# A change to a kernel

A Trainium2 kernel in raw Bass. Each change is traced through the code before it is run; then its result is given, and at the end why.

## The inputs

From the reference program:

~~~python
kernel_name = 'mk_gnn_preln_d4_gnn_r16_60fa2c'
~~~

The reference program's inputs, by name, type and shape:

~~~text
x: float32 [6250, 16]
src: int32 [206250]
dst: int32 [206250]
edge_attr_16: float32 [206250, 16]
edge_attr_8: float32 [206250, 8]
edge_type_90: int32 [206250]
L0_gnn_W1: float32 [16, 32]
L0_gnn_b1: float32 [32]
L0_gnn_W2: float32 [32, 16]
L0_gnn_b2: float32 [16]
L1_gnn_W_msg: float32 [16, 256]
L1_gnn_b_msg: float32 [256]
L1_gnn_W_attn: float32 [16, 256]
L1_gnn_b_attn: float32 [256]
L2_gnn_Ws: float32 [16, 16]
L2_gnn_Wa: float32 [1, 48]
L2_gnn_weight: float32 [30, 16, 16]
L2_gnn_w_comp: float32 [90, 30]
L3_gnn_root_w: float32 [16, 16]
L3_gnn_root_b: float32 [16]
L3_gnn_edge_w: float32 [8, 256]
L3_gnn_edge_b: float32 [256]
~~~

## The kernel

This version passes the check below. Parts that the changes do not touch are left out, as marked.

~~~python
import concourse.bass as bass
from concourse import mybir
from contextlib import ExitStack
N, E, F = 6250, 206250, 16
P = 125
C = E // P
J = N // P
R = 90
NB = 30
D8 = 8
BL = 50
NBL = C // BL
HALF = (NBL - 1) // 2
B1 = 10
NB1 = C // B1
THIRD = NB1 // 3
GROUPS = (2, 2, 2)
NG3 = len(GROUPS)
AT = sum(GROUPS)
NA = B1 - AT
SUB = 33
SUBW = C // SUB
MAXES = 2 * B1 - 1
CH = F * F
ROW = 3 * CH
AR = 36288
KX = 6 * F + 3
TW = F + 1
K9 = D8 + 1
PW = F * K9
BIG = 1e38
FAR = 1.0e6
EPS = 1e-5
NARROW = ("conv1", "conv2", "rel", "nn")
WIDTH = {"conv1": F, "conv2": F, "rel": 2 * F, "nn": F}
GROW = {"conv1": F, "conv2": F, "rel": TW, "nn": PW}
PICKED = NARROW
Q4 = 4
NODES = 5
NCH = 10
TAIL = ((0, 20), (20, 40), (40, J))
NT = len(TAIL)
QUADS = tuple(tuple((a, min(a + Q4, hi)) for a in range(lo, hi, Q4)) for lo, hi in TAIL)
TRIOS = tuple(tuple((a, min(a + 3, hi)) for a in range(lo, hi, 3)) for lo, hi in TAIL)
NQUAD = tuple(sum(len(t) for t in QUADS[:c]) for c in range(NT + 1))
NTRIO = tuple(sum(len(t) for t in TRIOS[:c]) for c in range(NT + 1))
ROOTS = ("deg", "ln1", *(f"ln2_{c}" for c in range(NT)), *(f"ln3_{n}" for n in range(NCH)),
         *(f"ln4_{c}" for c in range(NT)))
PARTS = 3
LANES = 8
TP1, TJ = 128, 49
NG = (TJ + LANES - 1) // LANES
SOLO = (NG - 1) * LANES * F
CHUNKS = {"conv1": (4, 3), "conv2": (4, 3), "rel": (3, 3), "nn": (4, 3)}
NQ = {L: sum(c) for L, c in CHUNKS.items()}
XP = {"conv1": 27, "conv2": 28, "rel": 24, "nn": 27}
NP = {L: BL - n for L, n in XP.items()}
TRI = 3
NTRI = XP["nn"] // TRI
NPAIR = XP["rel"] // 2
HC = XP["rel"] // 2
PUTS = {"conv1": 1, "conv2": 1, "rel": 2, "nn": 0}
QW = Q4 * P
FOURTH = ("conv2", "nn")
def acc_slot(L, q):
    return 3 if q == 6 and L in FOURTH else q % 3
def acc_at(L, q):
    return 1536 if acc_slot(L, q) == 3 else 2048 + acc_slot(L, q) * 512
def last_use(L, q):
    if acc_slot(L, q) == 3:
        return q - NQ[L]
    if q >= 3:
        return q - 3
    return q + 3 - NQ[L] if L in FOURTH else NQ[L] - 3 + (q - NQ[L]) % 3 - NQ[L]
def picked_cols(L, q):
    return P * min(Q4, XP[L] - Q4 * q)
def chunk_cols(L, i):
    return sum(picked_cols(L, q) for q in range(sum(CHUNKS[L][:i]), sum(CHUNKS[L][:i + 1])))
def graph_layers(nc, A, out):
    f32, i32, bf16, fp16 = mybir.dt.float32, mybir.dt.int32, mybir.dt.bfloat16, mybir.dt.float16
    ALU, ACT, AX = mybir.AluOpType, mybir.ActivationFunctionType, mybir.AxisListType
    X = AX.X
    ctx = ExitStack()
    with ctx:
        def sb(name, shape, dt=f32):
            return ctx.enter_context(nc.sbuf_tensor(name, shape, dt))
        def dram(name, shape, dt=f32):
            return nc.dram_tensor(name, shape, dt).ap()
        sems = {}
        def S(name):
            if name not in sems:
                sems[name] = ctx.enter_context(nc.semaphore(name))
            return sems[name]
        def pooled(L):
            return NP[L]
        def total(L, key):
            nq = NQ[L]
            codes = 64 if L == "rel" else 48
            return {"g0": 16 * pooled(L) * (HALF + 1), "g1": 16 * pooled(L) * HALF,
                    "r0": 16 * (HALF + 1), "r1": 16 * HALF, "run": NBL, "hg": 16, "hs": 16,
                    "ns0": 16 * (TAIL[0][1] - TAIL[0][0]), "ns1": 16 * (TAIL[1][1] - TAIL[1][0]),
                    "ns2": 16 * (TAIL[2][1] - TAIL[2][0]), "merged": 1, "tt": 1, "cs": 1, "cb": 1,
                    "code0": codes * (HALF + 1), "code1": codes * HALF, "tb": 1,
                    "oh": 2 * NBL, "acc": nq * NBL, "mk": nq * NBL,
                    "sum": nq * NBL, "put": PUTS[L] * NBL}[key]
        def upto(L, key, value):
            return value + sum(total(M, key) for M in NARROW[:NARROW.index(L)])
# ... lines 108 to 144 left out
        TB = sb("TB", [TP1, PARTS, NG * LANES * F], bf16)
        lane = sb("lane", [128, NG + 1])
        lanei = sb("lanei", [128, 2], i32)
        fold = sb("fold", [128, TW])
        foldt = sb("foldt", [F, 128])
        wt = sb("wt", [R, PARTS, CH], bf16)
        foldw = sb("foldw", [128, PW])
        w3 = sb("w3", [F, PW + F])
        carryT = sb("carryT", [128, 128])
        headb = sb("headb", [P, 2 * F])
        arena = sb("arena", [128, AR])
        def ar(a, n):
            return arena[0:P, a:a + n]
        SR = ar(22400, 2 * BL * 2 * F)
        EA = ar(25600, 2 * BL * F)
        def one_hots(L, ats):
            return [arena[:, at:at + NG * ((chunk_cols(L, i) + 1) // 2)].bitcast(bf16).rearrange("p (g c) -> p g c", g=NG)
                    for i, at in enumerate(ats)]
        def codes(L, ats):
            return [arena[:, at:at + (XP[L] * P + 1) // 2].bitcast(fp16)[:, 0:XP[L] * P] for at in ats]
        def masks(at):
            return arena[:, at:at + 4 * QW].rearrange("p (s c) -> p s c", s=4)
        GC = ar(0, 2 * BL * F).rearrange("p (s t w) -> p s t w", s=2, t=BL)
        GR = ar(0, 2 * NP["rel"] * TW).rearrange("p (s t w) -> p s t w", s=2, t=NP["rel"])
        HW = ar(900, BL * TW).rearrange("p (t w) -> p t w", t=BL)
        HS = ar(1760, 2 * XP["rel"] * TW).rearrange("p (s t w) -> p s t w", s=2, t=XP["rel"])
        TR2 = ar(4940, HC * CH)
        OT = [arena[0:R, at:at + HC * P // 2].bitcast(bf16) for at in (8012, 8762)]
        TI = [arena[:, at:at + XP["rel"] * P // 2].bitcast(fp16) for at in (30100, 31600)]
        GN = ar(0, 2 * NP["nn"] * PW).rearrange("p (s t w) -> p s t w", s=2, t=NP["nn"])
        GB = {"conv1": GC, "conv2": GC, "rel": GR, "nn": GN}
        X6 = ar(3200, BL * 50).bitcast(bf16).rearrange("p (c k) -> p c k", k=100)
        X6T = arena[0:KX, 6000:6000 + 2 * B1 * P // 2].bitcast(bf16).rearrange("p (s c) -> p s c", s=2)
        r1 = ar(14400, BL * F).rearrange("p (c f) -> p c f", f=F)
        r2 = ar(15200, BL * F).rearrange("p (c f) -> p c f", f=F)
        V = ar(2580, BL * TW)
        MR = V[:, 0:BL * F].rearrange("p (t c) -> p t c", t=BL)
        SC2 = V[:, BL * F:BL * TW]
        TM = ar(8624, XP["nn"] * PW)
        MN = ar(24000, BL * F).rearrange("p (t c) -> p t c", t=BL)
        E9 = ar(12512, 2 * BL * K9).rearrange("p (s t k) -> p s t k", s=2, k=K9)
        OH = {"conv1": one_hots("conv1", (7250, 16000)), "conv2": one_hots("conv2", (7250, 16000)),
              "rel": one_hots("rel", (9520, 14770)), "nn": one_hots("nn", (13412, 26400))}
        PI = {"conv1": codes("conv1", (27200, 28950)), "conv2": codes("conv2", (27200, 28950)),
              "rel": codes("rel", (20020, 25600)), "nn": codes("nn", (20412, 31216))}
        LI = {"conv1": codes("conv1", (30700, 32450)), "conv2": codes("conv2", (30700, 32450)),
              "rel": codes("rel", (27100, 28600)), "nn": codes("nn", (32904, 34592))}
        HT = {L: arena[:, at:at + TJ * F] for L, at in (("conv1", 1600), ("conv2", 1600), ("rel", 3440), ("nn", 8624))}
        HR = {L: arena[:, at:at + TJ * F] for L, at in (("conv1", 2400), ("conv2", 2400), ("rel", 4240), ("nn", 9424))}
        MK = {"conv1": masks(1600), "conv2": masks(1600), "rel": masks(3440), "nn": masks(6624)}
        o = 0
        XM = ar(o, 3 * B1 * CH).rearrange("p (s t c) -> p s t c", s=3, t=B1); o += 3 * B1 * CH
        XD = ar(o, 3 * B1 * 2 * CH).rearrange("p (s t c) -> p s t c", s=3, t=B1); o += 3 * B1 * 2 * CH
        GH = ar(o, 3 * B1 * F).rearrange("p (s t f) -> p s t f", s=3, t=B1); o += 3 * B1 * F
        XT = arena[0:KX, o:o + 3 * B1 * P // 2].bitcast(bf16).rearrange("p (s c) -> p s c", s=3); o += 3 * B1 * P // 2
        W6 = arena[0:KX, o:o + CH].bitcast(bf16); o += CH
        KR = ar(o, 3 * 2 * B1).rearrange("p (s t k) -> p s t k", s=3, k=2); o += 6 * B1
        neg = ar(o, P); o += P
        DC = ar(o, CH); o += CH
        SC = ar(o, 2 * CH); o += 2 * CH
        DG = ar(o, P); o += P
        PB_END = o + 3 * NA * 2 * CH
        PB = ar(o, 3 * NA * 2 * CH).rearrange("p (s t c) -> p s t c", s=3, t=NA)
        CT = arena[:, o:o + 6 * P].rearrange("p (a c) -> p a c", a=6); o += 6 * P
        YT = arena[:, o:o + 6 * 126].rearrange("p (a c) -> p a c", a=6); o += 6 * 126
        FT = arena[:, o:o + 4 * P].rearrange("p (a c) -> p a c", a=4); o += 4 * P
        CB = ar(o, ROW); o += ROW
        HG = ar(o, ROW); o += ROW
        HM = ar(o, 3 * CH).rearrange("p (a c) -> p a c", a=3); o += 3 * CH
# ... lines 214 to 218 left out
        def paired(rows, a):
            if len(rows.shape) == 3:
                rows = rows.rearrange("p t c -> p (t c)")
            return rows.rearrange("p (x a o) -> p x a o", a=2, o=F)[:, :, a, :]
        NODE = ar(0, 2 * 5 * ROW).rearrange("p (s j c) -> p s j c", s=2, j=5)
# ... lines 224 to 237 left out
        CQ = 15
# ... lines 239 to 241 left out
        TR = arena[0:P, 16800:16800 + 4 * R * TW].rearrange("p (s c) -> p s c", s=4)
        TP = arena[0:P, 0:J * (PW + F)].rearrange("p (j c) -> p j c", j=J)
        HT32 = arena[0:2 * F, 0:J * P]
        XN = ar(8000, J * 48).bitcast(bf16).rearrange("p (j k) -> p j k", k=6 * F)
        NT6 = arena[0:6 * F, 10500:10500 + J * P // 2].bitcast(bf16)
        WR6 = arena[0:6 * F, 13700:13700 + R * TW // 2].bitcast(bf16)
        WRB = arena[0:F, 14500:14500 + 3 * R * TW // 2].bitcast(bf16).rearrange("p (a c) -> p a c", a=3)
        NS = ar(20000, J * 2 * F)
        nodeT = arena[0:F, 22000:22000 + J * P]
        PS = ctx.enter_context(nc.psum_tensor("PS", [128, 4096], f32))
# ... lines 252 to 269 left out
        def nodes(t):
            return t[0:N].rearrange("(p j) f -> p (j f)", p=P)
        def edges(t):
            return t.rearrange("(p c) -> p c", p=P)
        def edges_w(t):
            return t.rearrange("(p c) f -> p (c f)", p=P)
        def flat(t):
            return t.rearrange("p j f -> p (j f)")
        ea16 = edges_w(A["edge_attr_16"])
        ea8 = edges_w(A["edge_attr_8"])
        def blocks(step, half, fori):
            step(0, 0, 0, True)
            step(1, 1, 0, True)
            with fori(1, half) as k:
                step(2 * k, 0, k, False)
                step(2 * k + 1, 1, k, False)
            step(2 * half, 0, half, False)
        def lagged(step, half, fori):
            step(0, 0, 0, True, None)
            step(1, 1, 0, True, (0, 0, 0, True))
            step(2, 0, 1, False, (1, 1, 0, True))
            with fori(1, half - 1) as k:
                step(2 * k + 1, 1, k, False, (2 * k, 0, k, False))
                step(2 * k + 2, 0, k + 1, False, (2 * k + 1, 1, k, False))
            step(2 * half - 1, 1, half - 1, False, (2 * half - 2, 0, half - 1, False))
            step(2 * half, 0, half, False, (2 * half - 1, 1, half - 1, False))
        def wide_dma(eng, to, of, sem):
            for a, b in ((0, 112), (112, P)):
                eng.dma_start(to[a:b], of[a:b]).then_inc(S(sem), 16)
        def triples(step, fori):
            for s in range(3):
                step(s, s, 0, True)
            with fori(1, THIRD) as k:
                for s in range(3):
                    step(3 * k + s, s, k, False)
        block = ctx.enter_context(nc.Block())
        @block.sync
        def _(sp):
# ... lines 308 to 346 left out
            def pick_table(L, table):
                sp.dma_start(HT[L], table.rearrange("(p j) f -> p (j f)", p=TP1)).then_inc(S("n_ht"), 16)
# ... lines 349 to 356 left out
            for k in range(D8):
                sp.dma_start(w3[:, 0:PW].rearrange("i (o k) -> i o k", k=K9)[:, :, k:k + 1],
                             A["L3_gnn_edge_w"][k, :].rearrange("(o i) -> i o", i=F).unsqueeze(2), allow_slow_non_contiguous=True).then_inc(S("l_w3"), 16)
            sp.dma_start(w3[:, 0:PW].rearrange("i (o k) -> i o k", k=K9)[:, :, D8:K9],
                         A["L3_gnn_edge_b"].rearrange("(o i) -> i o", i=F).unsqueeze(2), allow_slow_non_contiguous=True).then_inc(S("l_w3"), 16)
            sp.dma_start(w3[:, PW:PW + F], A["L3_gnn_root_w"]).then_inc(S("l_w3"), 16)
            sp.wait_ge(S("l_w3"), 16 * 10)
            for a in range(LANES):
                sp.dma_start(foldw[a * F:(a + 1) * F, :], w3[:, 0:PW]).then_inc(S("l_w3"), 16)
            def narrow(L):
                def step(b, s, k, first):
                    if L == "rel" and not first:
                        sp.wait_ge(S("n_ot"), 2 * (b - 1))
                    elif not first:
                        sp.wait_ge(S("n_mk"), upto(L, "mk", NQ[L] * (b - 1)))
                    at, n = b * (BL * P) + NP[L] * P, XP[L] * P
                    if L == "rel":
                        sp.dma_start(TI[s], d_type[bass.ds(at, n)].partition_broadcast(128)).then_inc(S(f"n_code{s}"), 16)
                    sp.dma_start(PI[L][s], d_pick[bass.ds(at, n)].partition_broadcast(128))\
                        .then_inc(S(f"n_code{s}"), 16)
                    sp.dma_start(LI[L][s][0:3 * F], d_lane[:, bass.ds(at, n)].unsqueeze(1).broadcast_to([3, F, n]))\
                        .then_inc(S(f"n_code{s}"), 16)
                    sp.dma_start(LI[L][s][3 * F:128], d_lane[0, bass.ds(at, n)].partition_broadcast(128 - 3 * F))\
                        .then_inc(S(f"n_code{s}"), 16)
                    if L == "conv1":
                        if not first:
                            sp.wait_ge(S("split"), b - 1)
                        sp.dma_start(EA[:, s * BL * F:(s + 1) * BL * F],
                                     ea16[:, bass.ds(b * (BL * F), BL * F)]).then_inc(S(f"ea_{s}"), 16)
                    if L == "nn":
                        if not first:
                            sp.wait_ge(S("n_e9"), b - 1)
                        sp.dma_start(EA[:, s * BL * D8:(s + 1) * BL * D8],
                                     ea8[:, bass.ds(b * (BL * D8), BL * D8)]).then_inc(S(f"ea_{s}"), 16)
                blocks(step, HALF, sp.Fori)
            narrow("conv1")
            for c, (lo, hi) in enumerate(TAIL):
                sp.wait_ge(S("h_conv2"), c + 1)
                sp.dma_start(nodes(d_tab["conv2"])[:, lo * F:hi * F], flat(h[:, lo:hi, :])).then_inc(S("tab_conv2"), 16)
            sp.wait_ge(S("tab_conv2"), 16 * (NT + 1))
            pick_table("conv2", d_tab["conv2"])
            narrow("conv2")
            sp.wait_ge(S("h_soft"), 1)
            for n, k in enumerate(("attn", "msg")):
                w = paired(W1F, n)
# ... lines 402 to 421 left out
            def features(b, s):
                sp.dma_start(XT[:, s, :], d_x6[:, bass.ds(b * (B1 * P), B1 * P)]).then_inc(S(f"soft_x{s}"), 16)
            def flags(b, s):
                sp.dma_start(KR[:, s], edges_w(d_kr)[:, bass.ds(b * (2 * B1), 2 * B1)].rearrange("p (t k) -> p t k", k=2))\
                    .then_inc(S(f"soft_k{s}"), 16)
            def put_sums(b, s, t, n):
                for a, table in enumerate(d_sums):
                    wide_dma(sp, edges_w(table)[:, bass.ds(b * (B1 * CH) + t * CH, n * CH)].rearrange("p (t c) -> p t c", t=n),
                             XD[:, s, t:t + n, a * CH:(a + 1) * CH], f"soft_s{s}")
            def store(b, s, done):
                sp.wait_ge(S("soft_sum"), (B1 - 2) * b + B1 // 2 - 1)
                wide_dma(sp, edges_w(d_smax)[:, bass.ds(b * (B1 * CH), B1 * CH)],
                         XM[:, s].rearrange("p t c -> p (t c)"), f"soft_s{s}")
                sp.wait_ge(S("soft_row"), b + 1)
                put_sums(b, s, 0, B1 // 2)
                sp.wait_ge(S("soft_done"), done)
                put_sums(b, s, B1 // 2, B1 // 2)
            def soft(b, s, k, first, last=False):
                if not last:
                    if not first or s >= 1:
                        sp.wait_ge(S("soft_mm"), NG3 * b)
                    features(b + 2, (s + 2) % 3)
                if not first:
                    sp.wait_ge(S("soft_done"), b - 2)
                flags(b, s)
                if not first or s == 2:
                    store(b - 2, (s + 1) % 3, b - 1)
# ... lines 449 to 475 left out
            for c, (lo, hi) in enumerate(TAIL):
                sp.wait_ge(S("h_nn"), c + 1)
                sp.dma_start(nodes(d_feat)[:, lo * F:hi * F], flat(h[:, lo:hi, :])).then_inc(S("tab_feat"), 16)
                sp.wait_ge(S("nn_rows"), c + 1)
                sp.dma_start(d_nn.rearrange("(p j) c -> p j c", p=P)[:, lo:hi, :], TP[:, lo:hi, 0:PW]).then_inc(S("tab_nn"), 16)
            sp.wait_ge(S("tab_feat"), 16 * (2 * NT + 2))
            pick_table("nn", d_feat)
# ... lines 483 to 498 left out
            def gather(dst, table, index, sem):
                gp.indirect_dma_start(out=dst, out_offset=None, in_=table,
                                      in_offset=bass.IndirectOffsetOnAxis(ap=index, axis=0)).then_inc(S(sem), 16)
            def scatter(table, index, src, sem):
                gp.indirect_dma_start(out=table, out_offset=bass.IndirectOffsetOnAxis(ap=index, axis=0), in_=src,
                                      in_offset=None, bounds_check=table.shape[0] - 1, oob_is_err=False).then_inc(S(sem), 16)
# ... lines 505 to 515 left out
            def narrow(L):
                g = GB[L]
                for b in range(NBL):
                    s = b % 2
                    if b >= 2 and L == "rel":
                        gp.wait_ge(S("n_gc"), b - 1)
                    elif b >= 2:
                        gp.wait_ge(S("n_run"), upto(L, "run", b - 1))
                    for t in range(pooled(L)):
                        gather(g[:, s, t, :], d_tab[L], index[L][:, b * BL + t:b * BL + t + 1], f"n_g{s}")
                w = WIDTH[L]
                gp.wait_ge(S("n_r0"), upto(L, "r0", 16 * (HALF + 1)))
                gp.wait_ge(S("n_r1"), upto(L, "r1", 16 * HALF))
                gather(headb[:, 0:w], d_run[L], head_pos[:, :], "n_hg")
                gp.wait_ge(S("n_merged"), upto(L, "merged", 1))
                scatter(d_run[L], head_row[:, :], headb[:, 0:w], "n_hs")
                gp.wait_ge(S("n_hs"), upto(L, "hs", 16))
                for c, (lo, hi) in enumerate(TAIL):
                    for j in range(lo, hi):
                        gather(NS[:, j * w:(j + 1) * w], d_run[L], endpos[:, j:j + 1], f"n_ns{c}")
# ... lines 536 to 573 left out
        def _(act):
            def store_runs(L):
                w = WIDTH[L]
                run = edges_w(d_run[L])
                return lambda b, s: act.dma_start(run[:, bass.ds(b * (BL * w), BL * w)],
                                                  SR[:, s * BL * w:(s + 1) * BL * w]).then_inc(S(f"n_r{s}"), 16)
            act.wait_ge(S("l_dst"), 32)
            act.dma_start(first_dst[:, :], edges(A["dst"])[:, 0:1], allow_slow_non_contiguous=True).then_inc(S("l_fd"), 16)
            def root(name, lo=0, hi=J):
                act.wait_ge(S("root_var"), ROOTS.index(name) + 1)
                act.activation(st2[:, lo:hi], st1[:, lo:hi], ACT.Sqrt).then_inc(S("root_std"), 1)
            for n in range(12):
                act.wait_ge(S("code_p"), n // 4 + 1)
                w = min(4, CQ - 4 * (n % 4)) * P
                at = n % 8 * 512
                act.activation(codeT[:, n // 4, (n % 4) * QW:(n % 4) * QW + w], PS[0:C // CQ, at:at + w], ACT.Copy)\
# ... lines 590 to 592 left out
            def put(L, b, s):
                act.wait_ge(S("n_sum"), upto(L, "sum", NQ[L] * (b + 1)))
                act.activation(GC[:, s, NP[L]:BL, :], PS[0:P, 3584:3584 + XP[L] * F].rearrange("p (t f) -> p t f", f=F),
                               ACT.Copy).then_inc(S("n_put"), 1)
            def pooled_rows(b, s, k, first):
                act.wait_ge(S(f"n_g{s}"), upto("rel", f"g{s}", 16 * NP["rel"] * (k + 1)))
                if not (first and s == 0):
                    act.wait_ge(S("n_run"), upto("rel", "run", b))
                act.activation(HW[:, 0:NP["rel"], :], GR[:, s], ACT.Copy).then_inc(S("n_gc"), 1)
            def put_half(b, s, first, c):
                act.wait_ge(S("n_sum"), upto("rel", "sum", NQ["rel"] * b + CHUNKS["rel"][0] * (c + 1)))
                if not first:
                    act.wait_ge(S("n_run"), upto("rel", "run", b - 1))
                act.activation(HS[:, s, c * HC:(c + 1) * HC, :],
                               PS[0:P, 3584 + c * HC * TW:3584 + (c + 1) * HC * TW].rearrange("p (t f) -> p t f", f=TW),
                               ACT.Copy).then_inc(S("n_put"), 1)
            def edge_rows(b, s, k, first):
                act.wait_ge(S(f"ea_{s}"), 16 * (HALF + 1 - s) + 16 * (k + 1))
                if not first:
                    act.wait_ge(S("n_run"), upto("nn", "run", b - 1))
                act.activation(E9[:, s, :, 0:D8], EA[:, s * BL * D8:(s + 1) * BL * D8].rearrange("p (t k) -> p t k", k=D8),
                               ACT.Copy).then_inc(S("n_e9"), 1)
            def x6_out(b, s, k, first, g):
                i = 5 * s + g
                act.wait_ge(S("x6_tr"), 5 * b + g + 1)
                if not first or i >= 2:
                    act.wait_ge(S(f"x6_{i % 2}"), 80 * k + 16 * (i // 2))
                bank = PS[0:KX, (i % 2) * 1024:(i % 2) * 1024 + B1 * 64].bitcast(bf16)\
                    .rearrange("p (t c) -> p t c", t=B1)
                act.activation(X6T[:, i % 2, :].rearrange("p (t c) -> p t c", t=B1), bank[:, :, 0:P],
                               ACT.Copy).then_inc(S("x6_ev"), 1)
                act.wait_ge(S("x6_ev"), 5 * b + g + 1)
                act.dma_start(d_x6[:, bass.ds(b * (BL * P) + g * (B1 * P), B1 * P)], X6T[:, i % 2, :])\
                    .then_inc(S(f"x6_{i % 2}"), 16)
            def picked(L):
                store = store_runs(L)
                x6 = L == "conv1"
                def step(b, s, k, first, last):
                    if L == "rel" and last:
# ... lines 632 to 676 left out
            def scaled(b, s, k, t):
                n = t - AT
                act.wait_ge(S("soft_am"), NA * b + n + 1)
                if n == 0:
                    act.wait_ge(S(f"soft_late_g{s}"), 16 * NA * (k + 1))
                    if not isinstance(b, int) or b >= 3:
                        act.wait_ge(S("soft_num"), 4 * (b - 2))
                bank = (4 + n % 2) * 512
                for i in range(F):
                    ins = act.activation(PB[:, s, n, 2 * F * i:2 * F * (i + 1)], PS[0:P, bank + 2 * F * i:bank + 2 * F * (i + 1)],
                                         ACT.Copy, scale=GH[:, s, t, i:i + 1])
                ins.then_inc(S("soft_ap"), 1)
            def first_rows(b, s):
                act.wait_ge(S("soft_first"), b + 1)
                act.wait_ge(S("soft_sum"), (B1 - 2) * b + 1)
                act.activation(XD[:, s, 0, :], PS[0:P, 3584:4096], ACT.Copy).then_inc(S("soft_row"), 1)
            def last_keep(b, s):
                act.activation(DG, ident[0:P, 0:P], ACT.Copy, scale=KR[:, s, B1 - 1, 1:2])
            def last_rows(b, s):
                act.wait_ge(S("soft_last"), b + 1)
                if not isinstance(b, int) or b < NB1 - 1:
                    act.wait_ge(S("soft_carry"), b + 2)
                act.activation(XD[:, s, B1 - 1, :], PS[0:P, 3072:3584], ACT.Copy).then_inc(S("soft_done"), 1)
# ... lines 700 to 759 left out
            for c, (lo, hi) in enumerate(TAIL):
# ... lines 761 to 770 left out
                act.wait_ge(S("nn_ev"), NTRIO[c + 1])
                act.activation(tmp2[:, lo:hi, :], TP[:, lo:hi, PW:PW + F], ACT.Copy).then_inc(S("nn_rows"), 1)
            picked("nn")
        @block.tensor
        def _(pe):
# ... lines 776 to 803 left out
            def carries(L, slot):
                w = WIDTH[L]
                pe.wait_ge(S("n_run"), upto(L, "run", NBL))
                tail = SR[:, slot * BL * w:(slot + 1) * BL * w].rearrange("p (t f) -> p t f", f=w)[:, BL - 1, :]
                pe.transpose(PS[0:w, 3072:3072 + P], tail, ident[0:P, 0:P]).then_inc(S("n_tt"), 1)
                pe.wait_ge(S("n_cs"), upto(L, "cs", 1))
                pe.transpose(PS[0:P, 3584:3584 + w], carryT[0:w, 0:P], ident[0:w, 0:w]).then_inc(S("n_cb"), 1)
            def node_transposes(sem, n, a, e):
                if n >= 2:
                    pe.wait_ge(S(sem + "_ev"), n - 1)
                for j in range(a, e):
                    at = (n % 2) * 512 + (j - a) * P
                    ins = pe.transpose(PS[0:F, at:at + P], h[:, j, :], ident[0:P, 0:P])
                ins.then_inc(S(sem), 1)
            def split_tr(b, s, k, first, g):
                i = 5 * s + g
                if g == 0:
                    pe.wait_ge(S("split"), b + 1)
                if not first or i >= 2:
                    pe.wait_ge(S("x6_ev"), 5 * b + g - 1)
                bank = PS[0:KX, (i % 2) * 1024:(i % 2) * 1024 + B1 * 64].bitcast(bf16)\
                    .rearrange("p (t c) -> p t c", t=B1)
                for t in range(B1):
                    ins = pe.transpose(bank[:, t, 0:P], X6[:, g * B1 + t, 0:KX], identb[0:P, 0:P])
                ins.then_inc(S("x6_tr"), 1)
            def pick(L, b, q, start):
# ... lines 830 to 834 left out
                if last_use(L, q) >= 0:
                    pe.wait_ge(S("n_mk"), upto(L, "mk", nq * b + last_use(L, q) + 1))
                elif not start:
                    pe.wait_ge(S("n_mk"), upto(L, "mk", nq * (b - 1) + nq + last_use(L, q) + 1))
                w = picked_cols(L, q)
                for g in range(NG - 1):
# ... lines 841 to 845 left out
                          OH[L][i][:, NG - 1, at:at + w], start=False, stop=True).then_inc(S("n_acc"), 1)
            def sum_lanes(L, b, q, start):
                if L == "rel" and (q == CHUNKS[L][0] or q == 0 and not start):
                    pe.wait_ge(S("n_put"), upto(L, "put", 2 * b + q // CHUNKS[L][0]))
                elif L != "nn" and q == 0 and not start:
                    pe.wait_ge(S("n_put"), upto(L, "put", b))
                pe.wait_ge(S("n_mk"), upto(L, "mk", NQ[L] * b + q + 1))
                for t in range(q * Q4, min(q * Q4 + Q4, XP[L])):
                    lanes = MK[L][:, acc_slot(L, q), t % Q4 * P:(t % Q4 + 1) * P]
                    if L == "nn":
                        u = t // TRI
                        if t % TRI == 0 and (u >= 3 or not start):
                            pe.wait_ge(S("n_pr"), NPAIR * NBL + NTRI * b + u - 2)
                        at = (u % 3) * 512 + (t % TRI) * PW
                        ins = pe.matmul(PS[0:P, at:at + PW], lanes, foldw[:, :], start=True, stop=True)
                    else:
                        w = GROW[L]
                        ins = pe.matmul(PS[0:P, 3584 + t * w:3584 + (t + 1) * w], lanes, fold[:, 0:w], start=True, stop=True)
                ins.then_inc(S("n_sum"), 1)
            def type_weights(b, j, start):
                c = int(j >= CHUNKS["rel"][0])
                if j == c * CHUNKS["rel"][0]:
                    pe.wait_ge(S("n_ot"), 2 * b + c + 1)
                for u in (2 * j, 2 * j + 1):
                    if u >= 4 or not start:
                        pe.wait_ge(S("n_pr"), NPAIR * b + u - 3)
                    for t in (2 * u, 2 * u + 1):
                        at = (u % 4) * 512 + t % 2 * CH
# ... lines 874 to 877 left out
            def picked(L):
                pe.wait_ge(S("n_tb"), upto(L, "tb", 1))
                nq = NQ[L]
                def step(b, s, k, first, last):
                    for q in range(nq):
                        pick(L, b, q, not last)
                        if q >= 2:
# ... lines 885 to 904 left out
            def hidden_out(c, a, e):
                for j in range(a, e):
                    at = 2048 + c * 512 + (j - TAIL[c][0]) * F
                    ins = pe.matmul(PS[0:P, at:at + F], HT32[:, j * P:(j + 1) * P], w2[:, :], start=True, stop=True)
                if e == TAIL[c][1]:
                    ins.then_inc(S("conv2_in"), 1)
# ... lines 911 to 928 left out
            def products(b, s, k, g):
                if g == 0:
                    pe.wait_ge(S(f"soft_x{s}"), 16 * (k + 1))
                    if not isinstance(b, int) or b > 0:
                        pe.wait_ge(S("soft_prod"), NG3 * b)
                if g == 2:
                    pe.wait_ge(S("soft_prod"), NG3 * b + 1)
                for n in range(GROUPS[g]):
                    bank, t = 2 * (g % 2) + n, 2 * g + n
                    ins = pe.matmul(PS[0:P, bank * 512:(bank + 1) * 512], XT[:, s, t * P:(t + 1) * P],
                                    W6[:, :], start=True, stop=True)
                ins.then_inc(S("soft_mm"), 1)
            def scalable(b, s, k, t):
                n = t - AT
                if n == 0:
                    pe.wait_ge(S(f"soft_x{s}"), 16 * (k + 1))
                if not isinstance(b, int) or NA * b + n >= 2:
                    pe.wait_ge(S("soft_ap"), NA * b + n - 1)
                pe.matmul(PS[0:P, (4 + n % 2) * 512:(5 + n % 2) * 512], XT[:, s, t * P:(t + 1) * P],
                          W6[:, :], start=True, stop=True).then_inc(S("soft_am"), 1)
            def first_sum(b, s):
                pe.wait_ge(S("soft_exp"), 6 * b + 6)
                pe.wait_ge(S("soft_num"), 4 * b + 1)
                bank = PS[0:P, 3584:4096]
                pe.matmul(bank, ident[0:P, 0:P], XD[:, s, 0, :], start=True, stop=False)
                pe.wait_ge(S("soft_carry"), b + 1)
                pe.matmul(bank, ident[0:P, 0:P], SC, start=False, stop=True).then_inc(S("soft_first"), 1)
            def last_sum(b, s):
                pe.wait_ge(S("soft_sum"), (B1 - 2) * (b + 1))
                bank = PS[0:P, 3072:3584]
                pe.matmul(bank, DG, XD[:, s, B1 - 2, :], start=True, stop=False)
                pe.matmul(bank, ident[0:P, 0:P], XD[:, s, B1 - 1, :], start=False, stop=True)\
                    .then_inc(S("soft_last"), 1)
            def soft(b, s, k, first, left):
# ... lines 963 to 970 left out
                for n in range(6):
                    if n == 4 and left >= 2:
                        scalable(b + 2, (s + 2) % 3, k + (s >= 1), AT)
                    if n == 4 and left >= 1:
                        products(b + 1, ahead, k1, 2)
                    pe.wait_ge(S("soft_max"), MAXES * b + min(B1 + 1 + 2 * n, MAXES))
                    if not first or 6 * s + n >= 2:
                        pe.wait_ge(S("soft_exp"), 6 * b + n - 1)
# ... lines 979 to 1063 left out
        def _(dve):
            v = nc.vector
            count = [0]
            def link(ins):
                count[0] += 1
                ins.then_inc(S("dve"), 1)
                dve.wait_ge(S("dve"), count[0])
            def bc(ap, n):
                return ap.unsqueeze(2).broadcast_to([ap.shape[0], ap.shape[1], n])
            def mid(ap, n):
                return ap.unsqueeze(1).broadcast_to([ap.shape[0], n, ap.shape[1]])
# ... lines 1075 to 1148 left out
            dve.wait_ge(S("l_w"), 16 * 11)
            v.tensor_copy(carryT[0:F, 0:P], small[0:F, 17:18].broadcast_to([F, P])).then_inc(S("wa"), 1)
            dve.wait_ge(S("gate_v"), 1)
            gv = small[0:P, 900:900 + F]
# ... lines 1153 to 1155 left out
            link(v.tensor_copy(wk[:, :].rearrange("i (r c) -> i r c", c=TW)[:, :, F],
                               PS[0:F, 512:513].broadcast_to([F, R])))
            v.tensor_copy(carryT[0:F, 0:P], small[0:F, 18:19].broadcast_to([F, P])).then_inc(S("wa"), 1)
            dve.wait_ge(S("gate_v"), 2)
            link(v.tensor_copy(gdst[:, :], PS[0:P, 1536:1536 + F]))
# ... lines 1161 to 1187 left out
            def node_rows(L):
                w = WIDTH[L]
                link(v.memset(carryT[:, 0:1], 0.0))
                dve.wait_ge(S("n_tt"), upto(L, "tt", 1))
                link(v.tensor_copy(small[0:w, 920:920 + P], PS[0:w, 3072:3072 + P]))
                v.tensor_tensor_scan(carryT[0:w, 1:P + 1], runT[0:w, :], small[0:w, 920:920 + P], 0.0,
                                     ALU.mult, ALU.add).then_inc(S("n_cs"), 1)
                dve.wait_ge(S("n_cb"), upto(L, "cb", 1))
                dve.wait_ge(S("n_hg"), upto(L, "hg", 16))
                v.tensor_tensor(headb[:, 0:w], headb[:, 0:w], PS[0:P, 3584:3584 + w], ALU.add).then_inc(S("n_merged"), 1)
            def tail_rows(L, c):
                w, (lo, hi) = WIDTH[L], TAIL[c]
                dve.wait_ge(S(f"n_ns{c}"), upto(L, f"ns{c}", 16 * (hi - lo)))
                ns = NS[:, lo * w:hi * w].rearrange("p (j c) -> p j c", j=hi - lo)
                link(v.tensor_tensor(ns, ns, bc(has[:, lo:hi], w), ALU.mult))
                return ns
# ... lines 1204 to 1210 left out
                def own_link(i):
                    n[0] += 1
                    i.then_inc(own, 1)
                    dve.wait_ge(own, 8 * b + n[0])
# ... lines 1215 to 1226 left out
            def picked(L):
# ... lines 1228 to 1230 left out
                def one_hot(b, s, k, i, lo, hi):
                    if lo == 0 and i == 0:
                        dve.wait_ge(S(f"n_code{s}"), upto(L, f"code{s}", (64 if L == "rel" else 48) * (k + 1)))
                    if lo == 0 and (not isinstance(b, int) or b > 0):
                        dve.wait_ge(S("n_acc"), upto(L, "acc", nq * (b - 1) + sum(CHUNKS[L][:i + 1])))
                    at, n = sum(CHUNKS[L][:i]) * QW, chunk_cols(L, i)
                    for c in range(lo, hi):
                        ins = v.tensor_scalar(OH[L][i][:, c, 0:n], PI[L][s][:, at:at + n], lane[:, c:c + 1], None, ALU.is_equal)
                    if hi == NG:
                        ins.then_inc(S("n_oh"), 1)
                def mask(b, s, q, start):
                    dve.wait_ge(S("n_acc"), upto(L, "acc", nq * b + q + 1))
                    if last_use(L, q) >= 0:
                        dve.wait_ge(S("n_sum"), upto(L, "sum", nq * b + last_use(L, q) + 1))
                    elif not start:
                        dve.wait_ge(S("n_sum"), upto(L, "sum", nq * (b - 1) + nq + last_use(L, q) + 1))
                    n = picked_cols(L, q)
                    v.scalar_tensor_tensor(MK[L][:, acc_slot(L, q), 0:n], LI[L][s][:, q * QW:q * QW + n], lane[:, NG:NG + 1],
                                           PS[:, acc_at(L, q):acc_at(L, q) + n],
                                           ALU.is_equal, ALU.mult).then_inc(S("n_mk"), 1)
                def scans(b, s, k, first, lo, hi):
                    if lo == 0:
                        if L in ("conv1", "conv2"):
                            dve.wait_ge(S(f"n_g{s}"), upto(L, f"g{s}", 16 * NP[L] * (k + 1)))
                            dve.wait_ge(S("n_put"), upto(L, "put", b + 1))
                        if not first or s == 1:
# ... lines 1257 to 1259 left out
                    for f in range(lo, hi):
                        if L == "nn":
                            data = MN[:, :, f]
                        elif L == "rel":
                            data = MR[:, :, f] if f < F else HW[:, :, f - F]
                        else:
                            data = GC[:, s, :, f]
                        ins = v.tensor_tensor_scan(r[:, s, :, f], keep[:, bass.ds(b * BL, BL)], data,
                                                   0.0 if first and s == 0 else r[:, 1 - s, BL - 1:BL, f],
                                                   ALU.mult, ALU.add)
                    if hi == w:
                        ins.then_inc(S("n_run"), 1)
                def product(b, s, u):
                    if u == 0:
                        dve.wait_ge(S("n_e9"), b + 1)
                    dve.wait_ge(S("n_sum"), upto(L, "sum", nq * b + (TRI * u + TRI - 1) // Q4 + 1))
                    at = (u % 3) * 512
                    v.tensor_tensor(TM[:, u * TRI * PW:(u + 1) * TRI * PW].rearrange("p (t o k) -> p t o k", t=TRI, k=K9),
                                    PS[0:P, at:at + TRI * PW].rearrange("p (t o k) -> p t o k", t=TRI, k=K9),
                                    E9[:, s, NP[L] + u * TRI:NP[L] + (u + 1) * TRI, :].unsqueeze(2).broadcast_to([P, TRI, F, K9]),
                                    ALU.mult).then_inc(S("n_pr"), 1)
                def picked_messages(b, s):
                    dve.wait_ge(S("n_pr"), NPAIR * NBL + NTRI * (b + 1))
                    v.tensor_reduce(MN[:, NP[L]:BL, :], TM.rearrange("p (t o k) -> p t o k", o=F, k=K9), X, ALU.add)\
                        .then_inc(S("n_dve"), 1)
                def weigh_rows(b, s, k):
                    n, own = NP[L], S("n_dve")
                    dve.wait_ge(S(f"n_g{s}"), upto(L, f"g{s}", 16 * n * (k + 1)))
                    rows = GN[:, s].rearrange("p t (o k) -> p t o k", k=K9)
                    v.tensor_tensor(rows, rows, E9[:, s, 0:n, :].unsqueeze(2).broadcast_to([P, n, F, K9]),
                                    ALU.mult).then_inc(own, 1)
                def pooled_messages(b, s):
                    n, own = NP[L], S("n_dve")
                    dve.wait_ge(own, 12 * NBL + 3 * b + 2)
                    rows = GN[:, s].rearrange("p t (o k) -> p t o k", k=K9)
                    v.tensor_reduce(MN[:, 0:n, :], rows, X, ALU.add).then_inc(own, 1)
                    dve.wait_ge(own, 12 * NBL + 3 * b + 3)
                def type_hot(b, s, c):
                    if c or not isinstance(b, int) or b > 0:
                        dve.wait_ge(S("n_w"), NPAIR * (b - 1) + NPAIR // 2 * (c + 1)) if not isinstance(b, int) or b > 0 else None
                    v.tensor_scalar(OT[c][:, :], TI[s][0:R, c * HC * P:(c + 1) * HC * P], lane[0:R, 0:1], None, ALU.is_equal)\
                        .then_inc(S("n_ot"), 1)
                def relate(b, s, j):
# ... lines 1303 to 1307 left out
                    for u in (2 * j, 2 * j + 1):
                        dve.wait_ge(S("n_w"), NPAIR * b + u + 1)
                        at = (u % 4) * 512
                        to = (2 * u - c * HC) * CH
                        v.tensor_tensor(TR2[:, to:to + 2 * CH].rearrange("p (t o i) -> p t o i", t=2, i=F),
                                        PS[0:P, at:at + 2 * CH].rearrange("p (t o i) -> p t o i", t=2, i=F),
                                        HS[:, s, 2 * u:2 * u + 2, 0:F].unsqueeze(2).broadcast_to([P, 2, F, F]),
                                        ALU.mult).then_inc(S("n_pr"), 1)
                def fold_inputs(b, c):
                    dve.wait_ge(S("n_pr"), NPAIR * b + NPAIR // 2 * (c + 1))
                    at = NP["rel"] + c * HC
                    v.tensor_reduce(HW[:, at:at + HC, 0:F], TR2.rearrange("p (t o i) -> p t o i", o=F, i=F), X, ALU.add)\
                        .then_inc(S("n_dve"), 1)
                def gate(b, s):
                    n, own = NP["rel"], S("n_dve")
                    dve.wait_ge(S("n_gc"), b + 1)
                    v.tensor_tensor(SC2[:, 0:n], HW[:, 0:n, F], gate_e[:, bass.ds(b * BL, n)], ALU.add)
                    v.tensor_tensor(SC2[:, n:BL], HS[:, s, :, F], gate_e[:, bass.ds(b * BL + n, BL - n)], ALU.add).then_inc(own, 1)
                    dve.wait_ge(own, 8 * NBL + 4 * b + 3)
                    v.tensor_tensor(MR, HW[:, :, 0:F], bc(SC2, F), ALU.mult).then_inc(own, 1)
                    dve.wait_ge(own, 8 * NBL + 4 * b + 4)
# ... lines 1329 to 1361 left out
                def step(b, s, k, first, last):
                    final = isinstance(b, int) and b == NBL - 1
                    mask(b, s, 0, not last)
                    if L == "nn" and last:
                        product(last[0], last[1], 6)
                    one_hot(b, s, k, 1, 0, 4)
                    if L == "nn" and last:
                        product(last[0], last[1], 7)
                    mask(b, s, 1, not last)
                    one_hot(b, s, k, 1, 4, NG)
                    if L == "nn" and last:
                        product(last[0], last[1], 8)
                    mask(b, s, 2, not last)
                    if L == "nn":
                        if last:
                            picked_messages(last[0], last[1])
                            dve.wait_ge(S("n_dve"), 12 * NBL + 3 * last[0] + 1)
                        product(b, s, 0)
                    if not final:
                        one_hot(b + 1, 1 - s, k + s, 0, 0, 4)
                    mask(b, s, 3, not last)
                    if L == "nn":
                        product(b, s, 1)
                    if not final:
                        one_hot(b + 1, 1 - s, k + s, 0, 4, NG)
                    if L == "nn":
                        product(b, s, 2)
                        product(b, s, 3)
                        if last:
                            weigh_rows(*last[0:3])
# ... lines 1392 to 1394 left out
                        mask(b, s, 5, not last)
                        product(b, s, 4)
                        if last:
                            scans(*last, 0, 8)
# ... lines 1399 to 1458 left out
            def aggregate(c):
                lo, hi = TAIL[c]
                ns, hs = tail_rows("conv1", c), h[:, lo:hi, :]
                link(v.tensor_tensor(hs, ns, hs, ALU.add))
                v.tensor_tensor(hs, hs, bc(dinv[:, lo:hi], F), ALU.mult).then_inc(S("agg1"), 1)
            def second_input(c):
                lo, hi = TAIL[c]
                dve.wait_ge(S("conv2_in"), c + 1)
                v.tensor_tensor(h[:, lo:hi, :], PS[0:P, 2048 + c * 512:2048 + c * 512 + (hi - lo) * F]
                                .rearrange("p (j f) -> p j f", f=F), bc(dinv[:, lo:hi], F), ALU.mult).then_inc(S("h_conv2"), 1)
# ... lines 1469 to 1492 left out
            def wide_row(row):
                return row.rearrange("p (i o) -> p i o", o=F)
            def top(b, s, n):
# ... lines 1496 to 1506 left out
                else:
                    t = MAXES - 1 - n
                    v.scalar_tensor_tensor(XM[:, s, t, :], XM[:, s, t + 1, :], KR[:, s, t + 1, 0:1],
                                           XM[:, s, t, :], ALU.add, ALU.max).then_inc(S("soft_max"), 1)
            def product(b, s, g):
                n, t, at = GROUPS[g], 2 * g, 2 * (g % 2) * 512
                dve.wait_ge(S("soft_mm"), NG3 * b + g + 1)
                v.tensor_tensor(XD[:, s, t:t + n, :].rearrange("p t (i c) -> p (t i) c", i=F),
                                PS[0:P, at:at + n * 512].rearrange("p (x c) -> p x c", c=2 * F),
                                bc(GH[:, s, t:t + n, :].rearrange("p t i -> p (t i)"), 2 * F),
                                ALU.mult).then_inc(S("soft_prod"), 1)
            def weigh(b, s, t, n):
                dve.wait_ge(S("soft_exp"), 6 * b + (B1 - t) // 2)
                rows = XD[:, s, t:t + n, :] if t < AT else PB[:, s, t - AT:t - AT + n, :]
                sums = XD[:, s, t:t + n, :]
                v.tensor_tensor(paired(sums, 1), paired(rows, 1), paired(sums, 0), ALU.mult).then_inc(S("soft_num"), 1)
            def carry(b, s):
                dve.wait_ge(S("soft_exp"), 6 * b + 6)
                rows = XD[:, (s + 2) % 3, B1 - 1, :]
                if not isinstance(b, int) or b > 0:
                    dve.wait_ge(S("soft_last"), b)
                    rows = PS[0:P, 3072:3584]
                v.tensor_tensor(SC.rearrange("p (i a o) -> p i a o", i=F, a=2), rows.rearrange("p (i a o) -> p i a o", i=F, a=2),
                                wide_row(DC).unsqueeze(2).broadcast_to([P, F, 2, F]), ALU.mult).then_inc(S("soft_carry"), 1)
            def row_sum(b, s, t):
                to, last = XD[:, s, t, :], XD[:, s, t - 1, :]
                if t == 1:
                    dve.wait_ge(S("soft_first"), b + 1)
                    last = PS[0:P, 3584:4096]
                else:
                    if t in (2, 4, 6):
                        dve.wait_ge(S("soft_num"), 4 * b + t // 2 + 1)
                    dve.wait_ge(S("soft_sum"), (B1 - 2) * b + t - 1)
                v.scalar_tensor_tensor(to, last, KR[:, s, t, 1:2], to, ALU.mult, ALU.add).then_inc(S("soft_sum"), 1)
            def first_product(b, s, k):
                dve.wait_ge(S(f"soft_g{s}"), 16 * AT * (k + 1))
                if not isinstance(b, int) or b >= 3:
                    dve.wait_ge(S(f"soft_s{s}"), 160 * k)
                product(b, s, 0)
            def late_sums(b, s):
                weigh(b, s, 0, 2)
                carry(b, s)
                row_sum(b, s, 1)
                weigh(b, s, 2, 2)
                row_sum(b, s, 2)
                row_sum(b, s, 3)
                weigh(b, s, 4, 2)
                weigh(b, s, AT, NA)
                for t in range(4, B1 - 1):
                    row_sum(b, s, t)
            def first_block():
                dve.wait_ge(S("soft_k0"), 16)
                first_product(0, 0, 0)
                top(0, 0, 0)
                product(0, 0, 1)
                top(0, 0, 1)
                product(0, 0, 2)
                for n in range(2, MAXES):
                    top(0, 0, n)
                first_product(1, 1, 0)
# ... lines 1567 to 1695 left out
_OUTS = [((N, F), 'float32')]
def kernel(**inputs):
# ... lines 1698 to 1703 left out
    for name in sorted(inputs):
        a = _np.ascontiguousarray(inputs[name])
        arrays[f"in_{name}"] = a
        args[name] = nc.dram_tensor(f"in_{name}", a.shape, _mybir.dt.from_np(a.dtype), kind="ExternalInput").ap()
    out = nc.dram_tensor("out_0", _OUTS[0][0], _mybir.dt.float32, kind="ExternalOutput").ap()
# ... lines 1709 to 1712 left out
~~~

## The check

Each version is built for the chip and then run in the instruction-level simulator with its race detector on. The run must end, and the outputs must be finite and agree with the reference within bounds. A version can fail by a data race, a semaphore race, a deadlock, NaN or inf, wrong values, a read of memory that it has not written, or a refusal by the build. The simulator fills memory that was never written with NaN and refuses most reads of bytes that still belong to an earlier tile. The race detector takes semaphore waits and drains, with what follows from them, as order. Queue order serves between TensorE's matmuls and transposes, except in the row-tile case below; on another engine it does not order a compute instruction's write after an earlier compute instruction's read, whatever the distance. It also counts as data races, when nothing orders them, two engines on one PSUM bank and 32-partition quadrant, reads included; two matmuls from different row tiles of one tiling mode into one bank and quadrant; and two Pool instructions in which different Q7 cores both read or both write the same 16 partitions, the cores being counted from each operand's start partition. A wait on an engine's compute instruction covers its earlier compute instructions. Most reads of SBUF or PSUM bytes last written under another tensor's name are refused, padding included.

## Change 1, to the kernel above

~~~diff
--- before.py
+++ after.py
@@ -53,10 +53,10 @@
 SOLO = (NG - 1) * LANES * F
 CHUNKS = {"conv1": (4, 3), "conv2": (4, 3), "rel": (3, 3), "nn": (4, 3)}
 NQ = {L: sum(c) for L, c in CHUNKS.items()}
-XP = {"conv1": 27, "conv2": 28, "rel": 24, "nn": 27}
+XP = {"conv1": 28, "conv2": 28, "rel": 24, "nn": 28}
 NP = {L: BL - n for L, n in XP.items()}
 TRI = 3
-NTRI = XP["nn"] // TRI
+NTRI = (XP["nn"] + TRI - 1) // TRI
 NPAIR = XP["rel"] // 2
 HC = XP["rel"] // 2
 PUTS = {"conv1": 1, "conv2": 1, "rel": 2, "nn": 0}
@@ -157,6 +157,7 @@
             return arena[0:P, a:a + n]
         SR = ar(22400, 2 * BL * 2 * F)
         EA = ar(25600, 2 * BL * F)
+        EA8 = ar(24800, 2 * BL * D8)
         def one_hots(L, ats):
             return [arena[:, at:at + NG * ((chunk_cols(L, i) + 1) // 2)].bitcast(bf16).rearrange("p (g c) -> p g c", g=NG)
                     for i, at in enumerate(ats)]
@@ -180,18 +181,18 @@
         V = ar(2580, BL * TW)
         MR = V[:, 0:BL * F].rearrange("p (t c) -> p t c", t=BL)
         SC2 = V[:, BL * F:BL * TW]
-        TM = ar(8624, XP["nn"] * PW)
+        TM = ar(8336, XP["nn"] * PW)
         MN = ar(24000, BL * F).rearrange("p (t c) -> p t c", t=BL)
-        E9 = ar(12512, 2 * BL * K9).rearrange("p (s t k) -> p s t k", s=2, k=K9)
+        E9 = ar(12368, 2 * BL * K9).rearrange("p (s t k) -> p s t k", s=2, k=K9)
         OH = {"conv1": one_hots("conv1", (7250, 16000)), "conv2": one_hots("conv2", (7250, 16000)),
-              "rel": one_hots("rel", (9520, 14770)), "nn": one_hots("nn", (13412, 26400))}
+              "rel": one_hots("rel", (9520, 14770)), "nn": one_hots("nn", (13268, 25600))}
         PI = {"conv1": codes("conv1", (27200, 28950)), "conv2": codes("conv2", (27200, 28950)),
-              "rel": codes("rel", (20020, 25600)), "nn": codes("nn", (20412, 31216))}
+              "rel": codes("rel", (20020, 25600)), "nn": codes("nn", (20268, 30850))}
         LI = {"conv1": codes("conv1", (30700, 32450)), "conv2": codes("conv2", (30700, 32450)),
-              "rel": codes("rel", (27100, 28600)), "nn": codes("nn", (32904, 34592))}
+              "rel": codes("rel", (27100, 28600)), "nn": codes("nn", (32600, 34350))}
         HT = {L: arena[:, at:at + TJ * F] for L, at in (("conv1", 1600), ("conv2", 1600), ("rel", 3440), ("nn", 8624))}
         HR = {L: arena[:, at:at + TJ * F] for L, at in (("conv1", 2400), ("conv2", 2400), ("rel", 4240), ("nn", 9424))}
-        MK = {"conv1": masks(1600), "conv2": masks(1600), "rel": masks(3440), "nn": masks(6624)}
+        MK = {"conv1": masks(1600), "conv2": masks(1600), "rel": masks(3440), "nn": masks(6336)}
         o = 0
         XM = ar(o, 3 * B1 * CH).rearrange("p (s t c) -> p s t c", s=3, t=B1); o += 3 * B1 * CH
         XD = ar(o, 3 * B1 * 2 * CH).rearrange("p (s t c) -> p s t c", s=3, t=B1); o += 3 * B1 * 2 * CH
@@ -386,7 +387,7 @@
                     if L == "nn":
                         if not first:
                             sp.wait_ge(S("n_e9"), b - 1)
-                        sp.dma_start(EA[:, s * BL * D8:(s + 1) * BL * D8],
+                        sp.dma_start(EA8[:, s * BL * D8:(s + 1) * BL * D8],
                                      ea8[:, bass.ds(b * (BL * D8), BL * D8)]).then_inc(S(f"ea_{s}"), 16)
                 blocks(step, HALF, sp.Fori)
             narrow("conv1")
@@ -610,7 +611,7 @@
                 act.wait_ge(S(f"ea_{s}"), 16 * (HALF + 1 - s) + 16 * (k + 1))
                 if not first:
                     act.wait_ge(S("n_run"), upto("nn", "run", b - 1))
-                act.activation(E9[:, s, :, 0:D8], EA[:, s * BL * D8:(s + 1) * BL * D8].rearrange("p (t k) -> p t k", k=D8),
+                act.activation(E9[:, s, :, 0:D8], EA8[:, s * BL * D8:(s + 1) * BL * D8].rearrange("p (t k) -> p t k", k=D8),
                                ACT.Copy).then_inc(S("n_e9"), 1)
             def x6_out(b, s, k, first, g):
                 i = 5 * s + g
@@ -1272,11 +1273,12 @@
                 def product(b, s, u):
                     if u == 0:
                         dve.wait_ge(S("n_e9"), b + 1)
-                    dve.wait_ge(S("n_sum"), upto(L, "sum", nq * b + (TRI * u + TRI - 1) // Q4 + 1))
-                    at = (u % 3) * 512
-                    v.tensor_tensor(TM[:, u * TRI * PW:(u + 1) * TRI * PW].rearrange("p (t o k) -> p t o k", t=TRI, k=K9),
-                                    PS[0:P, at:at + TRI * PW].rearrange("p (t o k) -> p t o k", t=TRI, k=K9),
-                                    E9[:, s, NP[L] + u * TRI:NP[L] + (u + 1) * TRI, :].unsqueeze(2).broadcast_to([P, TRI, F, K9]),
+                    lo, hi = u * TRI, min((u + 1) * TRI, XP[L])
+                    dve.wait_ge(S("n_sum"), upto(L, "sum", nq * b + (hi - 1) // Q4 + 1))
+                    at, n = (u % 3) * 512, hi - lo
+                    v.tensor_tensor(TM[:, lo * PW:hi * PW].rearrange("p (t o k) -> p t o k", t=n, k=K9),
+                                    PS[0:P, at:at + n * PW].rearrange("p (t o k) -> p t o k", t=n, k=K9),
+                                    E9[:, s, NP[L] + lo:NP[L] + hi, :].unsqueeze(2).broadcast_to([P, n, F, K9]),
                                     ALU.mult).then_inc(S("n_pr"), 1)
                 def picked_messages(b, s):
                     dve.wait_ge(S("n_pr"), NPAIR * NBL + NTRI * (b + 1))
@@ -1371,6 +1373,7 @@
                     one_hot(b, s, k, 1, 4, NG)
                     if L == "nn" and last:
                         product(last[0], last[1], 8)
+                        product(last[0], last[1], 9)
                     mask(b, s, 2, not last)
                     if L == "nn":
                         if last:
~~~

### Trace

1. The hunks, in order.
 - XP conv1 27→28 and nn 27→28; NTRI becomes a ceiling, 9→10. This touches NP, CHUNKS column counts, `n_g` totals, the `n_pr` counts and PSUM banks `(u % 3) * 512`.
 - EA8, a new view at 24800, 800 words.
 - TM, E9, OH["nn"], PI["nn"], LI["nn"] and MK["nn"] move in the arena.
 - SP loads `ea8` into EA8; ScalarE `edge_rows` reads EA8.
 - `product` takes a short last group, `hi = min((u + 1) * TRI, XP[L])`.
 - The vector `step` adds `product(last[0], last[1], 9)` after product 8.

2. Arena for nn, in words. NP = 22.
 - GN is 2·22·144 = 6336, so 0..6336. MK is 2000, so 6336..8336. TM is 28·144 = 4032, so 8336..12368. E9 is 900, so 12368..13268.
 - `chunk_cols` is 2000 and 1500. OH[0] is 7·1000, so 13268..20268. PI[0] is 1750, so 20268..22018.
 - SR at width 16 is 22400..24000, MN 24000..24800, EA8 24800..25600. OH[1] is 7·750 = 5250, so 25600..30850. PI[1] is 30850..32600, and LI is 32600..34350 and 34350..36100, under AR = 36288.
 Of these, nothing overlaps inside the layer. HT["nn"] 8624..9408 lies in TM, and TM is written only after `n_sum`, which follows the PE's `n_tb` wait.

3. Does EA8 collide with rel's use of SR? Rel's SR is 3200 words, 22400..25600, so EA8 lies in its second slot. SP reaches nn's loads only after `sp.wait_ge(S("h_nn"), c + 1)`. By the printed flow, h_nn follows the tail gathers, which GpSimd issues after `n_r0` and `n_r1` are full, so rel's stores out of SR have landed. The carry transpose that reads SR also precedes `n_merged` and the tail gathers. EA8 has one writer (the DMA) and one reader (`edge_rows`, which waits `ea_{s}`). Reload waits `n_e9` at b − 1. This closes.

4. Conv1 with 28 picked. MK["conv1"] is 1600..3600 and X6 starts at 3200. Does slot 3 (3100..3600) strike X6? `acc_slot` gives 3 only for `L in FOURTH`, which leaves conv1 out, so 1600..3100 is used. OH[1] is 16000..21250, below SR. PI is 27200..28950 and 28950..30700, LI to 34200. These fit exactly, as for conv2. PSUM sums take 28·16 = 448 columns from 3584, ending at 4032. X6 transposes use banks 0 and 2, accumulators banks 4 to 6. Conv1 closes on printed lines.

5. The short group in `product`. u = 9: lo = 27, hi = 28, n = 1. The wait is 27 // 4 + 1 = 7 sums, TM columns 27·144..28·144, E9 rows 49..50, bank 9 % 3 = 0, columns 0..144. On the PE, t = 27 gives u = 9, `at = 0`, the same columns. Shapes agree. One PSUM input and one SBUF input is legal for VectorE.

6. Now the PSUM ring, since NTRI changed from a multiple of 3. The guard is
 `if t % TRI == 0 and (u >= 3 or not start): pe.wait_ge(S("n_pr"), NPAIR * NBL + NTRI * b + u - 2)`.
 Leave out the constant NPAIR·NBL.
 - Inside a block: u = 3 waits for product 0, u = 9 (bank 0) for count 10b + 7, product 6, the earlier user of bank 0. Correct.
 - Across blocks, old NTRI = 9: block b+1, u = 0 waits 9(b+1) − 2 = 9b + 7, product 6 of block b, the last user of bank 0. Correct.
 - Across blocks, new NTRI = 10: u = 0 waits 10(b+1) − 2 = 10b + 8, product 7 of block b. The last user of bank 0 is now u = 9, which needs count 10b + 10. The wait is two short.
 - u = 1 waits 10b + 9; bank 1 was last read by product 7 (10b + 8). u = 2 waits 10b + 10; bank 2 was last read by product 8. Both are enough.
 So only u = 0 of each later block is exposed.

7. Does another wait order it? For block 1, `sum_lanes("nn", 1, 0)` waits `n_mk` at 7 + 1, mask(1, 0). Vector order in step 1 is: mask 0, product 6, one_hot, product 7, mask 1, one_hot, product 8, product 9, mask 2. Mask 0 and product 7 both precede product 9, so neither covers it. Pick q = 2 waits for mask 5 of block 0 and pick 3 for mask 0 of block 1. The one-hot of chunk 1 also ends before product 8. Among this block's picks, only pick 5, which waits mask 2, would cover product 9. The printed PE lines are `pick(L, b, q, not last)` then `if q >= 2:`, after which lines are left out; sums trailing the picks by two put sum 0 beside pick 2, well before pick 5.
 The PE then writes PS columns 0..432 (t = 0, 1, 2 of block 1) while product 9 of block 0 still has to read columns 0..144 of bank 0. The Trainium skill also states that a TensorE write and a VectorE read in one bank and quadrant collide.

8. Could a deadlock come first? `sum_lanes(b, 6)` now waits at u = 9 for product 6 of block b, which VectorE runs in step b+1 after mask(b+1, 0). That mask needs pick(b+1, 0). If the PE issued sums 5 and 6 at the end of step b, before pick(b+1, 0), both engines would wait for ever. If it defers them behind picks 0 and 1 of the next step, it runs. Those PE lines are left out. The vector order fits deferral: product 6 (needs sum 5) comes right after mask 0, and product 8 (needs sum 6) right after mask 1. Deadlock stays a second possibility.

9. The last block's products 6 onward are in left-out lines after the loop, and no hunk alters them. `picked_messages` waits for 10(b+1). Fixed calls 6, 7, 8 would leave that count one short and hang at the end; a loop to NTRI would not. This cannot be settled, and it falls after the races of step 7.

10. Weighing. The layout, the new view and the shapes hold. The fault shown on printed lines is the bank-0 reuse: ring period 3, ten groups per block, and the guard at u = 0 covers product 7 rather than product 9. It arises at every block boundary of nn from block 0 to 1. A hang through step 8 is the rival. The forecast is a data race on PSUM bank 0 between the PE's matmul for u = 0 and VectorE's product 9.

Verdict before the run: it fails with a data race (chance of passing: 4 in 100).

### Result

The version failed with a data race.

~~~text
PsumBankConflict: PSUM bank conflict (core 0): PE WRITE(PS) and the earlier DVE READ(PS) both use PSUM bank 0, partitions 0-31, and nothing orders them: the earlier instruction is DVE instruction #11426 and engine PE is only synchronized with DVE instructions through #11420.
Prior Instruction I-30863 : DVE TensorTensor wait:S[n_sum]>=667 out=[dt.float32@arena_set+12224:[[36288, 125], [1, 144]]] in=[dt.float32@PS_set:[[4096, 125], [1, 144]], dt.float32@arena_set+12809:[[36288, 125], [9, 1], [0, 16], [1, 9]]] op=AluOpType.mult  update:S[n_pr]++1
Current Instruction I-25470 :  PE Matmult wait:S[n_pr]>=404 out=[dt.float32@PS_set:[[4096, 125], [1, 144]]] in=[dt.float32@foldw_set:[[144, 128], [1, 144]], dt.float32@arena_set+6336:[[36288, 128], [1, 125]]] start_tensor_calc=True stop_tensor_calc=True tile_size=(128, 128) tile_position=(0, 0) 
~~~

## Trying a fix

Steps 6 and 7 found it: PE's `n_pr` wait of 404 is 396 + 10 - 2, `u = 0` of block 1; DVE's `n_sum` wait of 667 is 660 + 7, block 0's product 9. The guard must reach 406 there; clamping its offset at zero supplies that.

~~~diff
--- before.py
+++ after.py
@@ -857,5 +857,5 @@
                         u = t // TRI
                         if t % TRI == 0 and (u >= 3 or not start):
-                            pe.wait_ge(S("n_pr"), NPAIR * NBL + NTRI * b + u - 2)
+                            pe.wait_ge(S("n_pr"), NPAIR * NBL + NTRI * b + max(u - 2, 0))
                         at = (u % 3) * 512 + (t % TRI) * PW
                         ins = pe.matmul(PS[0:P, at:at + PW], lanes, foldw[:, :], start=True, stop=True)
~~~

At `u` 0 to 2 of a later block the wait now covers all ten earlier products; from `u = 3` it is unchanged. Product 9 stands before `mask` 2 and needs sum 6 of its own block, which the message shows already issued, so the longer wait should close no cycle. The main risk is left out: if the products after the last block stop at 8, `picked_messages` hangs one count short. Chance of passing: 80 in 100.

The patched version passed the check.

The run confirms the ordering: with the longer wait at `u = 0` the conflict is gone and nothing hangs, though the patched version was not run on a chip. The patch cures the fault. At `u = 1` the count is one higher than before, but the wait at `u = 0` has already reached it, so no overlap is given up there. The forecast's risk of a short count after the last block rested on left-out lines, and the simulator did not meet it.

## Why change 1 failed

The PE's three-bank ring for nn is guarded by the position of the group three earlier. Across a block boundary that names the bank's last user only when NTRI is a multiple of 3; at 9 it was, and that protected these lines. The rule comes from the code's arithmetic. A chip could give wrong results: the Trainium skill states that a TensorE write and a VectorE read of one bank and quadrant at the same time raise `PSUM_COLLISION`.

The trace in hindsight. Step 6 decided it, and the message bears out its count for `u = 0`. Step 7 found no other wait covering product 9; its "sum 0 beside pick 2" rested on left-out lines, and the message bears out the missing order.

Step 4 is false in "X6 transposes use banks 0 and 2": each view spans `B1 * 64` = 640 words, so banks 0 and 1, then 2 and 3. Its conclusion stands, since conv1's accumulators are banks 4 to 6. Step 8 is inexact in placing product 8 "right after mask 1": the one-hots of `one_hot(b, s, k, 1, 4, NG)` stand between.

Step 3's placing of `h_nn` rested on left-out lines. The patched version passes with only the guard altered, so the doubts of steps 8 (deadlock) and 9 (products after the loop) close for the simulator.

To carry over. When a change alters how many groups per block feed a ring of PSUM banks, recompute the cross-block wait for each slot: in a ring of three banks that starts again at bank 0 in each block, a guard of "three groups earlier" holds for every slot across blocks only if the group count is a multiple of three.
